# A change to a kernel

A Trainium2 kernel in raw Bass. Each change is traced through the code before it is run; then its result is given, and at the end why.

## The inputs

From the reference program:

~~~python
kernel_name = 'mk_cond_resid_d2_seqx_r2_135c8f'
~~~

The reference program's inputs, by name, type and shape:

~~~text
x: float32 [64, 128, 2048]
itok_B_0_15: int32 [64]
itok_B_78_3631: int32 [64]
L0_cond_weights: float32 [16, 128, 128]
L1_cond_log_dt: float32 [128]
L1_cond_C: float32 [128, 64, 2]
L1_cond_log_A_real: float32 [128, 64]
L1_cond_A_imag: float32 [128, 64]
L1_cond_D: float32 [128]
~~~

## The kernel

This version passes the check below. Parts that the changes do not touch are left out, as marked.

~~~python
import math
from contextlib import ExitStack
import concourse.bass as bass
from concourse import mybir
F32 = mybir.dt.float32
F16 = mybir.dt.float16
I32 = mybir.dt.int32
U8 = mybir.dt.uint8
ALU = mybir.AluOpType
ACT = mybir.ActivationFunctionType
P = 128
NB, H, T = 64, 128, 2048
NC = 16
NM = 64
Q = 256
NJ = T // Q
JJ = 2
NG = NJ // JJ
ROWS = JJ * NB
HT = H // 2
NS = 9
US = 8.0
KS = 256.0
ROUND = 1.5 * 2.0 ** 23
TWO_PI_HI = 6.28125
TWO_PI_LO = 2 * math.pi - TWO_PI_HI
LN2_HI = 0.693359375
LN2_LO = math.log(2.0) - LN2_HI
KROW = 3 * P
MUL, ADD, SUB = ALU.mult, ALU.add, ALU.subtract
TAPS = 30
PIECES = 5
BRIDGE = 9
RUNUP = 20
LENGTHS = 8
TURN = 44
WAVES = 5
XS = 6
STAGES = 4
KEPT, HELD, BOTH = 10, 4, 1
KEPT_PLACES = (8, 9, 4, 5, 6, 7, 0, 1, 2, 3)
SPLIT_FROM = NB - KEPT - HELD
HELD_FROM, BOTH_FROM = NB - HELD, NB - BOTH
RING = 6
EARLY = 16
PAIRS = H // 2
UN = 4
PEELED = 3
LOOPS = (PAIRS - 4 - PEELED + 1) // UN
def ap(t, offset, dims, parts=P, first=0):
    width = 1
    for n in t.shape[1:]:
        width *= n
    return bass.AP(t, offset + first * width, [[width, parts]] + [list(d) for d in dims])
def build(nc, x, cond, length, w_in, log_dt, c_in, log_a, a_im, d_in, out):
    u_dram = nc.dram_tensor("u_scratch", [H, ROWS, NG, Q], F32, kind="Internal")
    k_dram = nc.dram_tensor("k_scratch", [H, 2, KROW], F16, kind="Internal")
    ctx = ExitStack()
    with ctx:
        def sb(name, shape, dt, where=ctx):
            return where.enter_context(nc.sbuf_tensor(name, shape, dt))
        def sem(name):
            return ctx.enter_context(nc.semaphore(name))
        cond_sb = sb("cond_sb", [1, NB], I32)
        len_i = sb("len_i", [P, 1], I32)
        len_f = sb("len_f", [P, NG + 1], F32)
        row_i = sb("row_i", [P, 1], I32)
        row_f = sb("row_f", [P, 1], F32)
        pad = sb("pad", [P, 8], F32)
        d_col = sb("d_col", [P, 1], F32)
        act_in = sb("act_in", [P, 1], F32)
        ident = sb("ident", [P, P], F32)
# ... lines 73 to 80 left out
        w_f = sb("w_f", [P, NC, H], F32, mixing)
        x_f = [sb(f"x_f{i}", [P, T], F32, mixing) for i in range(XS - 2)]
        w_buf = [sb(f"w_buf{i}", [P, H], F32, mixing) for i in range(XS)]
        x_f += [sb(f"x_f{i}", [P, T], F32, mixing) for i in range(XS - 2, XS)]
        stage = [sb(f"stage{i}", [P, JJ, NG, Q], F32, mixing) for i in range(STAGES)]
        mixing.close()
        rows = ExitStack()
        u_row = [sb(f"u_row{i}", [P, 2, NG, Q], F32, rows) for i in range(3)]
        u_t = [sb(f"u_t{i}", [P, 2, 2, 2, NG * ROWS], F16, rows) for i in range(2)]
        sb("rows_pad", [P, (XS - 2) * T + (XS + NC) * H - (3 * 2 * NG * Q + 2 * 4 * NG * ROWS)], F32, rows)
        u_row += [sb("u_row3", [P, 2, NG, Q], F32, rows)]
        u_t += [sb("u_t2", [P, 2, 2, 2, NG * ROWS], F16, rows)]
        kept = [sb(f"kept{i}", [P, NG, Q], F32, rows) for i in range(KEPT)]
        rows.close()
        sb("mixing_bytes", [P, XS * T + (XS + NC) * H + KEPT * NG * Q], F32)
        making = ExitStack()
        waves = sb("waves", [P, 2 * NS + 1, H], F32, making)
# ... lines 98 to 107 left out
        tables = ExitStack()
        st_sb = [sb(f"st_sb{i}", [P, 2, 2, NG * ROWS], F16, tables) for i in range(2)]
        g_x = [sb(f"g_x{i}", [P, 2, Q], F32, tables) for i in range(2)]
        g_y = [sb(f"g_y{i}", [P, 2, Q], F32, tables) for i in range(2)]
        g_sb = [sb(f"g_sb{i}", [P, 2, 2, Q], F16, tables) for i in range(4)]
        gt_sb = [sb(f"gt_sb{i}", [P, 2, 2, 2, P], F16, tables) for i in range(2)]
        lam_sb = [sb(f"lam_sb{i}", [P, 2, 2, 2, NM], F16, tables) for i in range(2)]
        toep = [sb(f"toep{i}", [P, 2, 2, Q], F16, tables) for i in range(4)]
        u_t += [sb("u_t3", [P, 2, 2, 2, NG * ROWS], F16, tables)]
        tables.close()
        sb("making_bytes", [P, 9728 + 2 * NG * Q], F32)
# ... lines 119 to 130 left out
        ring_s = ExitStack()
        ring = [sb(f"ring{i}", [P, NG, Q], F32, ring_s) for i in range(RING)]
        ring_s.close()
        outs = ExitStack()
        x_t = [sb("x_t0", [P, 2, 2, NG * ROWS], F16, outs)]
        o_last = sb("o_sb3", [P, NG, Q], F32, outs)
        x_t += [sb("x_t1", [P, 2, 2, NG * ROWS], F16, outs)]
        o_sb = [sb(f"o_sb{i}", [P, NG, Q], F32, outs) for i in range(3)] + [o_last]
        outs.close()
        sb("shaping_bytes", [P, H * 16 + 256 + NS + 1 + 13 * H + 1 + P + 2 * HT * 16], F32)
        bank = ctx.enter_context(nc.psum_tensor("bank", [P, 8, 512], F32))
        s_in = [sem(f"s_in{i}") for i in range(5)]
        s_const, s_tr, s_dve, s_pool = (sem(n) for n in ("s_const", "s_tr", "s_dve", "s_pool"))
        s_turn, s_wave, s_abs = (sem(n) for n in ("s_turn", "s_wave", "s_abs"))
        s_tab, s_msk, s_zero = (sem(n) for n in ("s_tab", "s_msk", "s_zero"))
        s_km, s_kh, s_kl, s_kd = (sem(n) for n in ("s_km", "s_kh", "s_kl", "s_kd"))
        s_x = [sem(f"s_x{i}") for i in range(XS)]
        s_w = sem("s_w")
        s_mm, s_ev = sem("s_mm"), sem("s_ev")
        s_us = [sem(f"s_us{i}") for i in range(STAGES)]
        s_ring = [sem(f"s_ring{i}") for i in range(RING)]
        s_early, s_late, s_last, s_kept = (sem(n) for n in ("s_early", "s_late", "s_last", "s_kept"))
        s_ev_dve = sem("s_ev_dve")
        s_row = [[sem(f"s_row{i}_{h}") for h in range(2)] for i in range(4)]
        s_store = [sem(f"s_store{i}") for i in range(4)]
        s_t = [sem(f"s_t{i}") for i in range(4)]
        s_ut, s_uh, s_ul = (sem(n) for n in ("s_ut", "s_uh", "s_ul"))
        s_gx, s_gs, s_gh, s_g, s_go, s_lam = (
            sem(n) for n in ("s_gx", "s_gs", "s_gh", "s_g", "s_go", "s_lam"))
        s_gt = [sem(f"s_gt{i}") for i in range(2)]
        s_gturn = sem("s_gturn")
        s_st, s_sth, s_stl = (sem(n) for n in ("s_st", "s_sth", "s_stl"))
        s_xt, s_tz = sem("s_xt"), sem("s_tz")
        s_out, s_y, s_ov = (sem(n) for n in ("s_out", "s_y", "s_ov"))
        block = ctx.enter_context(nc.Block())
        class Chain:
            def __init__(self, eng, s):
                self.eng, self.s, self.n = eng, s, 0
            def __call__(self, ins):
                ins.then_inc(self.s, 1)
                self.n += 1
                self.eng.wait_ge(self.s, self.n)
        def slots(eng, body):
            for c in range(PAIRS + 2):
                body(0, c)
        def has(i, c):
            return not isinstance(i, int) or 0 <= c < PAIRS
        def half_buffer(n, j):
            if n < HELD_FROM:
                return kept[KEPT_PLACES[n - SPLIT_FROM]] if j else ring[(n - SPLIT_FROM) % RING]
            if j:
                return ring[(n - SPLIT_FROM) % RING]
            k = n - HELD_FROM
            t = x_f[XS - HELD // 2 + k // 2]
            return ap(t, k % 2 * NG * Q, [[Q, NG], [1, Q]])
        def split_halves(n):
            return [1] if n < HELD_FROM else [0] if n < BOTH_FROM else [0, 1]
        def wait(eng, s, value):
            if not isinstance(value, int) or value > 0:
                eng.wait_ge(s, value)
        def at(j):
            return (j % NG * JJ + j // NG) * NB
        def state(t, part, j):
            return ap(t, part * NG * ROWS + at(j), [[2 * NG * ROWS, 2], [1, NB]])
        def new_state(j):
            return bank[:, 0:2, at(j - 1):at(j - 1) + NB]
        def store_last(eng, j, v):
            eng.wait_ge(s_ov, 4 * PAIRS - 1 + v)
            dst = bass.AP(out.tensor, (H - 1) * T + j * NG * Q + v * 2 * Q, [[H * T, NB], [1, 2 * Q]])
            eng.dma_start(dst, o_sb[3][j * NB:(j + 1) * NB, 2 * v:2 * v + 2, :].rearrange("p g t -> p (g t)"))\
                .then_inc(s_store[3], 16)
        @block.sync
        def _(sp):
            sp.dma_start(cond_sb[:, :], cond.rearrange("(a b) -> a b", a=1)).then_inc(s_in[3], 16)
            sp.dma_start(w_f[:, :, :], w_in.rearrange("s c d -> c s d")).then_inc(s_in[2], 16)
            def load_x(n):
                wait(sp, s_mm, n - XS + 1)
                sp.dma_start(x_f[n % XS][:, :], x[n, :, :]).then_inc(s_x[n % XS], 16)
            def store_u(n, s):
                dst = bass.AP(u_dram, n * NG * Q, [[ROWS * NG * Q, H], [NB * NG * Q, JJ], [1, NG * Q]])
                sp.dma_start(dst, stage[n % STAGES][:, :, :, :].rearrange("p j a t -> p j (a t)")).then_inc(s, 16)
            def store_half(n, j, first, last, s):
                dst = bass.AP(u_dram, (first * ROWS + j * NB + n) * NG * Q, [[ROWS * NG * Q, last - first], [1, NG * Q]])
                sp.dma_start(dst, half_buffer(n, j)[first:last, :, :].rearrange("p a t -> p (a t)")).then_inc(s, 16)
            load_x(0)
            sp.dma_start(nat[0][:, 0:NM], log_a[:, :]).then_inc(s_in[0], 16)
            sp.dma_start(nat[0][:, NM:P], log_a[:, :]).then_inc(s_in[0], 16)
            sp.dma_start(nat[1][:, 0:NM], a_im[:, :]).then_inc(s_in[0], 16)
            sp.dma_start(nat[1][:, NM:P], a_im[:, :]).then_inc(s_in[0], 16)
            sp.dma_start(nat[2][:, 0:P], c_in.rearrange("h n c -> h (n c)")).then_inc(s_in[0], 16)
            sp.dma_start(nat[2][:, P:2 * P], c_in.rearrange("h n c -> h (n c)")).then_inc(s_in[0], 16)
            sp.dma_start(logs[:, 0, :], log_dt.partition_broadcast(P)).then_inc(s_in[1], 16)
            for n in range(1, XS):
                load_x(n)
            for n in range(NB):
                if 1 <= n <= NB - XS:
                    load_x(n + XS - 1)
                if n == LENGTHS:
                    for j in range(JJ):
                        sp.dma_start(len_i[j * NB:(j + 1) * NB, :], length.rearrange("(b a) -> b a", a=1),
                                     allow_slow_non_contiguous=True).then_inc(s_in[4], 16)
                    sp.dma_start(d_col[:, :], d_in.rearrange("(h a) -> h a", a=1)).then_inc(s_in[4], 16)
                sp.wait_ge(s_ev, 2 * (n + 1) if n < NB - 1 else 2 * NB - 1)
                if n < SPLIT_FROM:
                    store_u(n, s_us[n % STAGES])
                    continue
                for j in range(JJ):
                    if j in split_halves(n):
                        if (n, j) == (NB - 1, 1):
                            sp.wait_ge(s_ev_dve, 1)
                        store_half(n, j, 0, EARLY, s_early)
                for j in range(JJ):
                    if j not in split_halves(n):
                        store_half(n, j, 0, H, s_ring[(n - SPLIT_FROM) % RING])
            def load_u(i, c, h):
                wait(sp, s_ov, 4 * (UN * i + c - 4) + 2 * h + 2)
                sp.dma_start(u_row[c % 4][:, h, :, :].rearrange("p g q -> p (g q)"),
                             bass.AP(u_dram, (2 * (UN * i + c) + h) * (ROWS * NG * Q), [[NG * Q, ROWS], [1, NG * Q]]))\
                    .then_inc(s_row[c % 4][h], 16)
            def load_toeplitz(i, c):
                wait(sp, s_out, 4 * (UN * i + c - 3))
                src = bass.AP(k_dram, (UN * i + c) * (4 * KROW), [[1, P], [KROW, 4], [1, Q]])
                sp.dma_start(toep[c % 4][:, :, :, :].rearrange("p h a t -> p (h a) t"), src)\
                    .then_inc(s_t[c % 4], 16)
            def transpose_g(i, c):
                for lo in (0, NM):
                    sp.dma_start(gt_sb[c % 2][:, :, :, :, lo:lo + NM].rearrange("p h a b m -> p (h a b) m"),
                                 g_sb[c % 4][NM - lo:P - lo, :, :, :].rearrange("p h a t -> p (h a t)"),
                                 transpose=True).then_inc(s_gt[c % 2], 16)
            def store_out(i, c, h):
                o = 2 * (c % 2) + h
                if (c, h) == (PAIRS - 1, 1):
                    for v in range(2):
                        store_last(sp, 0, v)
                    return
                sp.wait_ge(s_ov, 4 * (UN * i + c) + 2 * h + 2)
                for j in range(JJ):
                    dst = bass.AP(out.tensor, (2 * (UN * i + c) + h) * T + j * NG * Q, [[H * T, NB], [1, NG * Q]])
                    sp.dma_start(dst, o_sb[o][j * NB:(j + 1) * NB, :, :].rearrange("p g t -> p (g t)"))\
                        .then_inc(s_store[o], 16)
            for r in range(STAGES):
                sp.wait_ge(s_us[r], 16 * len(range(r, SPLIT_FROM, STAGES)))
            for r in range(RING):
                sp.wait_ge(s_ring[r], 16 * len(range(r, BOTH_FROM - SPLIT_FROM, RING)))
            sp.wait_ge(s_early, 16 * (KEPT + HELD + BOTH))
            load_u(0, 0, 0)
            load_u(0, 0, 1)
            sp.wait_ge(s_kd, 80)
            load_toeplitz(0, 0)
            for h in range(2):
                load_u(0, 1, h)
            load_toeplitz(0, 1)
            def slot(i, c):
                if c == 1:
                    sp.wait_ge(s_late, 16 * HELD)
                if c == EARLY // 2 - 2:
                    sp.wait_ge(s_kept, 16 * KEPT)
                if has(i, c + 2) and c > 0:
                    load_u(i, c + 2, 0)
                if has(i, c + 1) and c > 0:
                    wait(sp, s_st, 7 * (UN * i + c) - 6)
                    sp.sem_inc(s_go, 1)
                    sp.wait_ge(s_g, 4 * (UN * i + c + 2))
                    sp.sem_inc(s_go, 1)
                    transpose_g(i, c + 1)
                if has(i, c - 2):
                    store_out(i, c - 2, 1)
                if c == 0:
                    for n in (NB - 2, NB - 1, NB - 4, NB - 3):
                        store_half(n, 0, EARLY, H, s_late)
                    load_u(i, c + 2, 0)
                if has(i, c + 2):
                    load_u(i, c + 2, 1)
                    load_toeplitz(i, c + 2)
                if c == 0:
                    store_half(NB - 1, 1, EARLY, H, s_last)
                elif c < EARLY // 2 - 2:
                    for n in range(SPLIT_FROM + 2 * c - 2, SPLIT_FROM + 2 * c):
                        store_half(n, 1, EARLY, H, s_kept)
                if has(i, c - 1):
                    store_out(i, c - 1, 0)
# ... lines 312 to 315 left out
        def _(pool):
# ... lines 317 to 337 left out
            PORTIONS = [(h, z) for h in range(2) for z in range(2)]
            def outer(i, c):
                r, n = c % 2, UN * i + c
                wait(pool, s_g, 4 * (n - 1))
                for dst, ta, tb in ((g_x, a_re, b_re), (g_y, a_imt, b_imt)):
# ... lines 343 to 352 left out
            def outer_lo(i, c):
                pool.wait_ge(s_gh, UN * i + c + 1)
                for h, z in PORTIONS:
                    part = slice(z * P, (z + 1) * P)
                    pool.tensor_tensor(out=g_sb[c % 4][:, h, 1, part], in0=g_x[c % 2][:, h, part],
                                       in1=g_sb[c % 4][:, h, 0, part], op=SUB).then_inc(s_g, 1)
            def make_lambda(i, c):
                n = UN * i + c
                wait(pool, s_st, 7 * (n - 1))
                for h, a in PORTIONS:
                    pool.tensor_tensor(out=lam_sb[c % 2][:, h, a, :, :], in0=eyes[:, :, :],
                                       in1=ap(lam_v, 8 * n + 4 * h + 2 * a, [[1, 2], [0, NM]]), op=MUL).then_inc(s_lam, 1)
            def weights(n):
                sel = pool.value_load(cond_sb[0:1, n:n + 1], min_val=0, max_val=NC - 1)
                wait(pool, s_mm, n - XS + 1)
                pool.tensor_tensor(out=w_buf[n % XS][:, :], in0=ap(w_f, sel * H, [[1, H]]), in1=ident[:, :], op=ADD)\
                    .then_inc(s_w, 1)
            do2 = Chain(pool, s_pool)
            pool.wait_ge(s_in[2], 16)
            pool.wait_ge(s_in[3], 16)
            for n in range(NB):
                weights(n)
# ... lines 375 to 382 left out
                if n == TAPS + PIECES + XS:
                    outer_lo(0, 0)
                    outer_lo(0, 1)
                    for k in range(2):
                        pool.wait_ge(s_kl, 2 * k + 2)
                        for part in range(2):
                            dst = bass.AP(k_dram, (2 * HT * k + part) * KROW + P, [[16, 16], [2 * KROW, HT], [1, 16]])
                            pool.dma_start(dst, k_body[k][:, part, :, :]).then_inc(s_kd, 16)
                    pool.wait_ge(s_kl, PIECES)
                    pool.dma_start(k_dram.ap()[:, :, 0:P], k_head[:, :, :]).then_inc(s_kd, 16)
            def slot(i, c):
                if has(i, c + 2):
                    outer(i, c + 2)
                if has(i, c + 1):
                    make_lambda(i, c + 1)
                if has(i, c + 2):
                    outer_lo(i, c + 2)
            slots(pool, slot)
        @block.tensor
        def _(pe):
            pe.wait_ge(s_const, 2)
            for _ in range(RUNUP):
                pe.matmul(bank[:, 0, 0:P], ident[:, :], ident[:, :], start=True, stop=True)
            def taps(piece, b):
                if piece == 0:
                    pe.wait_ge(s_tab, 1)
                if piece < PIECES - 1:
                    for h in range(32):
                        last = pe.matmul(bank[0:16, b, h * 16:(h + 1) * 16], k_lhs[:, 32 * piece + h, :],
                                         b_re[:, 32 * piece + h, :], start=True, stop=True)
                else:
                    last = pe.matmul(bank[:, b, 0:1], c_top[:, :], b_re[:, 0, 0:1], start=True, stop=True)
                last.then_inc(s_km, 1)
            def turned(piece, b):
                c, h = piece // 2, piece % 2
                pe.wait_ge(s_g, 4 * (c + 1))
                for a in range(2):
                    for tb in range(2):
                        k = 2 * a + tb
                        last = pe.matmul(bank[:, b, k * P:(k + 1) * P], g_sb[c][:, h, a, tb * P:(tb + 1) * P],
                                         swap[:, :, :].rearrange("p a m -> p (a m)"), start=True, stop=True)
                last.then_inc(s_gturn, 1)
            for n in range(NB):
                wait(pe, s_ev, 2 * (n - 1))
                if n == 1:
                    pe.wait_ge(s_in[0], 96)
                    srcs = [nat[0][:, 0:P], nat[1][:, 0:P],
                            ap(nat[2], 0, [[P, 2], [2, NM]]), ap(nat[2], 1, [[P, 2], [2, NM]])]
# ... lines 431 to 438 left out
                if 0 <= turn < 4:
                    turned(turn, 4 * (n % 2))
                pe.wait_ge(s_x[n % XS], 16 * (n // XS + 1))
                pe.wait_ge(s_w, n + 1)
                for k in (1, 2, 3, 0):
                    if k == 0 and 0 <= piece < PIECES:
                        pe.wait_ge(s_kl, piece + 1)
                    if k == 0 and 0 <= turn < 4:
                        pe.wait_ge(s_gt[turn // 2], 16 * (turn % 2 + 1))
                    last = pe.matmul(bank[:, 4 * (n % 2) + k, :], w_buf[n % XS][:, :],
                                     x_f[n % XS][:, k * 512:(k + 1) * 512], start=True, stop=True)
                last.then_inc(s_mm, 1)
            def transpose_u(i, c, k):
                q, g, n = k // NG, k % NG, UN * i + c
                if k % 8 == 0:
                    pe.wait_ge(s_row[c % 4][k // 8], 16 * (i + c // 4 + 1))
                if g == 0:
                    wait(pe, s_ul, 4 * n + q - 3)
                h, tb = q // 2, q % 2
                last = pe.transpose(bank[:, 4 + q, g * P:(g + 1) * P],
                                    u_row[c % 4][:, h, g, tb * P:(tb + 1) * P], ident[:, :])
                if g == NG - 1:
                    last.then_inc(s_ut, 1)
            SPLIT = ((0, 0), (1, 0), (0, 1))
            def inputs_to_state(i, c):
                n = UN * i + c
                pe.wait_ge(s_gt[c % 2], 32 * (UN // 2 * i + c // 2 + 1))
                pe.wait_ge(s_ul, 4 * n + 4)
                wait(pe, s_stl, 7 * n)
                for h in range(2):
                    for m, (tb, (a, b)) in enumerate((tb, ab) for tb in range(2) for ab in SPLIT):
                        last = pe.matmul(bank[:, h, 0:(NJ - 1) * NB], gt_sb[c % 2][:, h, a, 1 - tb, :],
                                         u_t[c % 4][:, h, tb, b, 0:(NJ - 1) * NB],
                                         start=(m == 0), stop=(m == 5))
                last.then_inc(s_st, 1)
            def advance(i, c, j):
                n = UN * i + c
                pe.wait_ge(s_lam, 4 * n + 4)
                pe.wait_ge(s_sth, 7 * n + j)
                pe.wait_ge(s_stl, 7 * n + j)
                for h in range(2):
                    for m, (a, b) in enumerate(SPLIT):
                        last = pe.matmul(bank[:, h, at(j):at(j) + NB],
                                         lam_sb[c % 2][:, h, a, :, :].rearrange("p k m -> p (k m)"),
                                         st_sb[c % 2][:, h, b, at(j):at(j) + NB], start=False, stop=(m == 2),
                                         skip_group_check=True)
                last.then_inc(s_st, 1)
            def out_part(i, c, k, between):
                h, gr, n = k // NG, k % NG, UN * i + c
                u, g, t, st = u_t[c % 4], g_sb[c % 4], toep[c % 4], st_sb[c % 2]
                y, col, rows_ = 2 + (k // 2) % 2, (gr % 2) * Q, slice(gr * ROWS, (gr + 1) * ROWS)
                if k == 0:
                    pe.wait_ge(s_tz, n + 1)
                    pe.wait_ge(s_xt, 2 * n + 2)
                if k % 2 == 0:
                    wait(pe, s_y, 4 * n + k // 2 - 1)
                if h == 0:
                    pe.wait_ge(s_sth, 7 * n + NG + gr)
                    pe.wait_ge(s_stl, 7 * n + NG + gr)
                first = True
                for tb in range(2):
                    for a in range(2):
                        for b in range(2 - a):
                            pe.matmul(bank[:, y, col + tb * P + NM:col + Q], u[:, h, tb, a, rows_],
                                      t[:, h, b, NM:Q - tb * P], start=first, stop=False, skip_group_check=True)
                            if first:
                                between(2 * k)
                            first = False
                    for b in range(2):
                        pe.matmul(bank[:, y, col + tb * P:col + tb * P + NM], x_t[c % 2][:, h, tb, rows_],
                                  t[:, h, b, 0:NM], start=False, stop=False, skip_group_check=True)
                for m, (a, b) in enumerate(SPLIT):
                    last = pe.matmul(bank[:, y, col:col + Q], st[:, h, a, gr * ROWS:(gr + 1) * ROWS],
                                     g[:, h, b, :], start=False, stop=(m == 2), skip_group_check=True)
                    if m == 0:
                        between(2 * k + 1)
                if k % 2 == 1:
                    last.then_inc(s_out, 1)
            def work(columns):
                pe.matmul(bank[:, 3, 0:columns], ident[:, :], ap(a_re, 0, [[1, columns]]), start=True, stop=True)
            pe.wait_ge(s_ev, 2 * (NB - 1))
            for _ in range(BRIDGE):
                work(512)
            pe.wait_ge(s_ev, 2 * NB - 1)
            pe.wait_ge(s_ev_dve, 1)
            for k in range(16):
                transpose_u(0, 0, k)
                if k % NG == NG - 1:
                    work(P)
            pe.wait_ge(s_zero, 1)
            def slot(i, c):
                now, before, after = has(i, c), has(i, c - 1), has(i, c + 1)
                def between(k):
                    if after:
                        transpose_u(i, c + 1, k)
                if c == 0:
                    inputs_to_state(i, c)
                    for k in range(8):
                        if 1 <= k <= 6:
                            work(P)
                            work(P)
                            advance(i, c, k)
                        for m in (2 * k - 2, 2 * k - 1) if 1 <= k <= 6 else range(12, 16) if k == 7 else ():
                            between(m)
                    return
                for k in range(8):
                    if k == 2 and now:
                        inputs_to_state(i, c)
                    if before:
                        out_part(i, c - 1, k, between)
                    if now and k >= 2:
                        advance(i, c, k - 1)
            slots(pe, slot)
        @block.scalar
        def _(act):
            act.wait_ge(s_const, 2)
            act.activation(act_in[:, :], ident[:, 0:1], ACT.Copy)
            def waves_of_turns():
                act.wait_ge(s_turn, 1)
                act.activation(waves[:, 0:NS, :], turns, ACT.Sin, scale=6.283185)
                act.activation(waves[:, 2 * NS, :], waves[:, NS, :], ACT.Sin, scale=3.1415925).then_inc(s_abs, 1)
                act.wait_ge(s_abs, 1)
                act.activation(turns, turns, ACT.Abs).then_inc(s_abs, 1)
                act.wait_ge(s_abs, 2)
                act.activation(turns, turns, ACT.Sin, scale=-6.283185, bias=quarter_turn[:, 0:1])\
                    .then_inc(s_wave, 1)
            def taps_hi(piece, b):
                act.wait_ge(s_km, piece + 1)
                half = slice(32 * (piece % 2), 32 * (piece % 2) + 32)
                act.activation(k_body[piece // 2][:, 0, half, :].rearrange("p h a -> p (h a)"),
                               bank[0:16, b, :], ACT.Copy).then_inc(s_kh, 1)
            def g_hi(i, c):
                n = UN * i + c
                act.wait_ge(s_gs, 4 * n + 4)
                wait(act, s_out, 4 * (n - 4))
                act.activation(g_sb[c % 4][:, :, 0, :], g_x[c % 2][:, :, :], ACT.Copy).then_inc(s_gh, 1)
            act.wait_ge(s_const, 12)
            for n in range(NB):
# ... lines 577 to 583 left out
                act.wait_ge(s_mm, n + 1)
                q = n - SPLIT_FROM
                if q < 0:
                    wait(act, s_us[n % STAGES], 16 * (n // STAGES))
                elif q == 0:
                    act.wait_ge(s_kd, 80)
                for j in range(JJ):
                    if q < 0:
                        to = stage[n % STAGES][:, j, :, :]
                    else:
                        to = half_buffer(n, j)
                        if n < HELD_FROM and j == 1 and KEPT_PLACES[q] < 2 * STAGES:
                            r = KEPT_PLACES[q] // 2
                            act.wait_ge(s_us[r], 16 * len(range(r, SPLIT_FROM, STAGES)))
                        if (n, j) == (NB - 1, 1):
                            continue
                        if n >= HELD_FROM or j == 0:
                            if j == (n >= HELD_FROM):
                                wait(act, s_ring[q % RING], 16 * (q // RING))
                    half = bank[:, 4 * (n % 2) + 2 * j:4 * (n % 2) + 2 * j + 2, :]
                    act.activation(to.rearrange("p a (b t) -> p (a b) t", t=P),
                                   half.rearrange("p a (b t) -> p (a b) t", t=P)[:, :, ::-1], ACT.Copy)\
                        .then_inc(s_ev, 1)
                if n == WAVES:
                    waves_of_turns()
# ... lines 609 to 611 left out
            def u_hi(i, c, q):
                n = UN * i + c
                act.wait_ge(s_ut, 4 * n + q + 1)
                if q == 0:
                    wait(act, s_out, 4 * (n - 3))
                act.activation(u_t[c % 4][:, q // 2, q % 2, 0, :], bank[:, 4 + q, :], ACT.Copy, scale=US)\
                    .then_inc(s_uh, 1)
            def fold_toeplitz(i, c):
                act.wait_ge(s_t[c % 4], 16 * (i + c // 4 + 1))
                act.activation(toep[c % 4][0:NM, :, :, 0:NM].rearrange("p h a t -> p (h a) t"),
                               toep[c % 4][NM:P, :, :, 0:NM].rearrange("p h a t -> p (h a) t"), ACT.Copy)\
                    .then_inc(s_tz, 1)
            def state_hi(i, c, j):
                n = UN * i + c
                act.wait_ge(s_st, 7 * n + j)
                if j == 1:
                    wait(act, s_out, 4 * (n - 1))
                act.activation(state(st_sb[c % 2], 0, j), new_state(j), ACT.Copy).then_inc(s_sth, 1)
            def out_evac(i, c, v):
                n = UN * i + c
                o = 2 * (c % 2) + v // 2
                act.wait_ge(s_out, 4 * n + v + 1)
                if v % 2 == 0 and (c >= 2 or not isinstance(i, int)):
                    act.wait_ge(s_store[o], 32 * (UN // 2 * i + c // 2))
                act.activation(o_sb[o][:, 2 * (v % 2):2 * (v % 2) + 2, :].rearrange("p g t -> p (g t)"),
                               bank[:, 2 + v % 2, :], ACT.Copy, scale=1.0 / (US * KS)).then_inc(s_y, 1)
# ... lines 638 to 641 left out
            def slot(i, c):
# ... lines 643 to 646 left out
                for what, of, k in steps if c else first:
                    if (c, what, of, k) == (1, "u", 2, 0):
                        act.wait_ge(s_late, 16 * HELD)
                    if (c, what, of, k) == (2, "o", 1, 2):
                        act.wait_ge(s_last, 16)
# ... lines 652 to 666 left out
        def _(dve):
            do = Chain(dve, s_dve)
            def ts(o, a, s1, s2, op0, op1=None):
                do(dve.tensor_scalar(o, a, s1, s2, op0, op1) if op1 else dve.tensor_scalar(o, a, s1, None, op0))
            def tt(o, a, b, op):
                do(dve.tensor_tensor(out=o, in0=a, in1=b, op=op))
            def stt(o, a, s, b, op0, op1):
                do(dve.scalar_tensor_tensor(out=o, in0=a, scalar=s, in1=b, op0=op0, op1=op1))
            def exponential(o, v, k, r, p, ki):
                ts(r, v, 88.0, -87.0, ALU.min, ALU.max)
                ts(k, r, 1 / math.log(2.0), ROUND, MUL, ADD)
                ts(k, k, ROUND, None, SUB)
                stt(r, k, -LN2_HI, r, MUL, ADD)
                stt(r, k, -LN2_LO, r, MUL, ADD)
                ts(p, r, 1 / 5040, None, MUL)
                for d in (720, 120, 24, 6, 2, 1):
                    stt(p, p, 1 / d, r, ADD, MUL)
                ts(ki, k, 127.0, 2.0 ** 23, ADD, MUL)
                stt(o, p, 1.0, ki.bitcast(F32), ADD, MUL)
            def rsqrt(y, d, t):
                ts(y.bitcast(I32), d.bitcast(I32), -0.5, float(0x5F3759DF), MUL, ADD)
                for _ in range(3):
                    tt(t, y, y, MUL)
                    tt(t, t, d, MUL)
                    ts(t, t, -0.5, 1.5, MUL, ADD)
                    tt(y, y, t, MUL)
            dve.wait_ge(s_tr, 1)
            do(dve.tensor_copy(logs[:, 1, :], bank[:, 4, 0:P]))
            for k, t in enumerate((ai, cr, ci)):
                do(dve.tensor_copy(t[:, :], bank[:, 5 + k, 0:P]))
            dve.wait_ge(s_in[1], 16)
            exponential(exps[:, :, :], logs[:, :, :], *(t[:, :, :] for t in ex), ex_i[:, :, :])
            dt, om, cy, f = exps[:, 0, :], omega[:, :], cycles[:, :], freq[:, :]
# ... lines 700 to 739 left out
            def complex_mul(o_re, o_im, x_re, x_im, y_re, y_im):
                tt(t1, x_re, y_re, MUL)
                tt(t2, x_im, y_im, MUL)
                tt(o_re, t1, t2, SUB)
                tt(t1, x_re, y_im, MUL)
                tt(t2, x_im, y_re, MUL)
                tt(o_im, t1, t2, ADD)
# ... lines 747 to 800 left out
            def product(dst, p1, f1, p2_, f2, op, z0, z, hn):
                for h0 in range(0, H, hn):
                    def v(t, o):
                        return ap(t, h0 * 16 + o, [[16, hn], [1, z]])
                    def fac(t, o):
                        return ap(t, o + h0, [[1, hn], [0, z]])
                    tmp = ap(tmp_t, 0, [[z, hn], [1, z]])
                    tt(v(dst, z0), v(p1, 0), fac(*f1), MUL)
                    tt(tmp, v(p2_, 0), fac(*f2), MUL)
                    tt(v(dst, z0), v(dst, z0), tmp, op)
# ... lines 811 to 817 left out
            for lo, re_at, im_at, sg in ((0, 0, 1, 1.0), (NM, 1, 0, -1.0)):
                part = slice(lo, lo + NM)
                for at, t, s in ((re_at, pw_re, 1.0), (im_at, pw_im, sg)):
                    hi = ap(lam_v, at, [[4, H]], NM, lo)
                    ts(hi, t[part, NS - 1, :], s, None, MUL)
                    stt(ap(lam_v, 2 + at, [[4, H]], NM, lo), t[part, NS - 1, :], s, hi, MUL, SUB)
            dve.sem_inc(s_tab, 1)
            dve.wait_ge(s_in[4], 16 * (JJ + 1))
            do(dve.tensor_copy(len_f[:, NG:NG + 1], len_i[:, :]))
            ts(d_col[:, :], d_col[:, :], KS, KS, MUL, ADD)
            dve.wait_ge(s_msk, 1)
            ts(row_i[:, :], row_i[:, :], NG * Q, None, ALU.bitwise_and)
            do(dve.tensor_copy(row_f[:, :], row_i[:, :]))
            tt(len_f[:, NG:NG + 1], len_f[:, NG:NG + 1], row_f[:, :], SUB)
            for g in range(NG):
                ts(len_f[:, g:g + 1], len_f[:, NG:NG + 1], float(-g * Q), None, ADD)
                ts(mask[:, g, :], mask_i[:, :], len_f[:, g:g + 1], None, ALU.is_ge)
            for piece in range(PIECES - 1):
                dve.wait_ge(s_kh, piece + 1)
# ... lines 837 to 842 left out
            dve.wait_ge(s_km, PIECES)
            tt(k_zero[:, 0:1], bank[:, 4 * ((TAPS + PIECES - 1) % 2), 0:1], d_col[:, :], ADD)
            do(dve.tensor_copy(k_head[:, 0, P - 1:P], k_zero[:, 0:1]))
            tt(k_head[:, 1, P - 1:P], k_zero[:, 0:1], k_head[:, 0, P - 1:P], SUB)
            dve.sem_inc(s_kl, 1)
            dve.wait_ge(s_mm, NB)
            dve.wait_ge(s_ring[(NB - 1 - SPLIT_FROM) % RING], 16 * ((NB - 1 - SPLIT_FROM) // RING))
            dve.tensor_copy(half_buffer(NB - 1, 1).rearrange("p a (b t) -> p (a b) t", t=P),
                            bank[:, 6:8, :].rearrange("p a (b t) -> p (a b) t", t=P)[:, :, ::-1]).then_inc(s_ev_dve, 1)
            def u_lo(i, c, q):
                dve.wait_ge(s_uh, 4 * (UN * i + c) + q + 1)
                t = u_t[c % 4]
                dve.scalar_tensor_tensor(out=t[:, q // 2, q % 2, 1, :], in0=bank[:, 4 + q, :], scalar=US,
                                         in1=t[:, q // 2, q % 2, 0, :], op0=MUL, op1=SUB).then_inc(s_ul, 1)
            def state_lo(i, c, j):
                dve.wait_ge(s_sth, 7 * (UN * i + c) + j)
                dve.tensor_tensor(out=state(st_sb[c % 2], 1, j), in0=new_state(j),
                                  in1=state(st_sb[c % 2], 0, j), op=SUB).then_inc(s_stl, 1)
            def first_half(i, c, part):
                n = UN * i + c
                if part == 0:
                    dve.wait_ge(s_ul, 4 * n + 4)
                    wait(dve, s_out, 4 * (n - 1))
                to = slice(NM, P) if part == 0 else slice(0, NM)
                dve.tensor_copy(x_t[c % 2][to, :, :, :].rearrange("p h b r -> p (h b) r"),
                                u_t[c % 4][NM:P, :, :, part, :].rearrange("p h b r -> p (h b) r")).then_inc(s_xt, 1)
            def overlay(i, c, v):
                dve.wait_ge(s_y, 4 * (UN * i + c) + v + 1)
                at = 4 * (c % 2) + v
                dve.memset(pad[0:1, at:at + 1], 0.0)
                g2 = slice(2 * (v % 2), 2 * (v % 2) + 2)
                dve.copy_predicated(o_sb[2 * (c % 2) + v // 2][:, g2, :].rearrange("p g (b t) -> p (g b) t", t=P),
                                    mask[:, g2, :].rearrange("p g (b t) -> p (g b) t", t=P),
                                    u_row[c % 4][:, v // 2, g2, :].rearrange("p g (b t) -> p (g b) t", t=P)[:, :, ::-1])\
                    .then_inc(s_ov, 1)
            for q in range(3):
                u_lo(0, 0, q)
            first = (("u", 0, 3), ("x", 0, 0), ("x", 0, 1), ("s", 0, 1), ("s", 0, 2), ("s", 0, 3),
                     ("u", 1, 0), ("s", 0, 4), ("s", 0, 5), ("u", 1, 1), ("s", 0, 6), ("u", 1, 2))
            def slot(i, c):
                steps = (("s", c - 1, 7), ("u", c, 3), ("o", c - 2, 3), ("u", c + 1, 0),
                         ("o", c - 1, 0), ("s", c, 1), ("x", c, 0), ("s", c, 2), ("x", c, 1), ("s", c, 3),
                         ("u", c + 1, 1), ("s", c, 4), ("o", c - 1, 1), ("s", c, 5), ("u", c + 1, 2), ("s", c, 6), ("o", c - 1, 2))
                for what, of, k in steps if c else first:
                    if has(i, of):
                        if what == "s":
# ... lines 889 to 891 left out
                        elif what == "x":
                            first_half(i, of, k)
                        else:
                            overlay(i, of, k)
            slots(dve, slot)
_INS = ["x", "itok_B_0_15", "itok_B_78_3631", "L0_cond_weights", "L1_cond_log_dt", "L1_cond_C",
        "L1_cond_log_A_real", "L1_cond_A_imag", "L1_cond_D"]
def kernel(**inputs):
# ... lines 900 to 905 left out
    for name in _INS:
        a = _np.ascontiguousarray(inputs[name])
        arrays[f"in_{name}"] = a
        args.append(nc.dram_tensor(f"in_{name}", a.shape, _mybir.dt.from_np(a.dtype), kind="ExternalInput").ap())
    shape = arrays["in_x"].shape
    args.append(nc.dram_tensor("out_0", shape, _mybir.dt.float32, kind="ExternalOutput").ap())
# ... lines 912 to 915 left out
~~~

## The check

Each version is built for the chip and then run in the instruction-level simulator with its race detector on. The run must end, and the outputs must be finite and agree with the reference within bounds. A version can fail by a data race, a semaphore race, a deadlock, NaN or inf, wrong values, a read of memory that it has not written, or a refusal by the build. The simulator fills memory that was never written with NaN and refuses most reads of bytes that still belong to an earlier tile.

## Change 1, to the kernel above

~~~diff
--- before.py
+++ after.py
@@ -30,7 +30,7 @@
 MUL, ADD, SUB = ALU.mult, ALU.add, ALU.subtract
 TAPS = 30
 PIECES = 5
-BRIDGE = 9
+BRIDGE = 4
 RUNUP = 20
 LENGTHS = 8
 TURN = 44
@@ -150,7 +150,7 @@
         s_us = [sem(f"s_us{i}") for i in range(STAGES)]
         s_ring = [sem(f"s_ring{i}") for i in range(RING)]
         s_early, s_late, s_last, s_kept = (sem(n) for n in ("s_early", "s_late", "s_last", "s_kept"))
-        s_ev_dve = sem("s_ev_dve")
+        s_ev_dve, s_near, s_tail = (sem(n) for n in ("s_ev_dve", "s_near", "s_tail"))
         s_row = [[sem(f"s_row{i}_{h}") for h in range(2)] for i in range(4)]
         s_store = [sem(f"s_store{i}") for i in range(4)]
         s_t = [sem(f"s_t{i}") for i in range(4)]
@@ -222,26 +222,6 @@
             sp.dma_start(logs[:, 0, :], log_dt.partition_broadcast(P)).then_inc(s_in[1], 16)
             for n in range(1, XS):
                 load_x(n)
-            for n in range(NB):
-                if 1 <= n <= NB - XS:
-                    load_x(n + XS - 1)
-                if n == LENGTHS:
-                    for j in range(JJ):
-                        sp.dma_start(len_i[j * NB:(j + 1) * NB, :], length.rearrange("(b a) -> b a", a=1),
-                                     allow_slow_non_contiguous=True).then_inc(s_in[4], 16)
-                    sp.dma_start(d_col[:, :], d_in.rearrange("(h a) -> h a", a=1)).then_inc(s_in[4], 16)
-                sp.wait_ge(s_ev, 2 * (n + 1) if n < NB - 1 else 2 * NB - 1)
-                if n < SPLIT_FROM:
-                    store_u(n, s_us[n % STAGES])
-                    continue
-                for j in range(JJ):
-                    if j in split_halves(n):
-                        if (n, j) == (NB - 1, 1):
-                            sp.wait_ge(s_ev_dve, 1)
-                        store_half(n, j, 0, EARLY, s_early)
-                for j in range(JJ):
-                    if j not in split_halves(n):
-                        store_half(n, j, 0, H, s_ring[(n - SPLIT_FROM) % RING])
             def load_u(i, c, h):
                 wait(sp, s_ov, 4 * (UN * i + c - 4) + 2 * h + 2)
                 sp.dma_start(u_row[c % 4][:, h, :, :].rearrange("p g q -> p (g q)"),
@@ -268,15 +248,54 @@
                     dst = bass.AP(out.tensor, (2 * (UN * i + c) + h) * T + j * NG * Q, [[H * T, NB], [1, NG * Q]])
                     sp.dma_start(dst, o_sb[o][j * NB:(j + 1) * NB, :, :].rearrange("p g t -> p (g t)"))\
                         .then_inc(s_store[o], 16)
-            for r in range(STAGES):
-                sp.wait_ge(s_us[r], 16 * len(range(r, SPLIT_FROM, STAGES)))
+            def first_rows():
+                for r in range(STAGES):
+                    sp.wait_ge(s_us[r], 16 * len(range(r, SPLIT_FROM, STAGES)))
+                for r in range(RING):
+                    sp.wait_ge(s_ring[r], 16 * len(range(r, HELD_FROM - SPLIT_FROM, RING)))
+                sp.wait_ge(s_early, 16 * KEPT)
+                for h in range(2):
+                    for j in range(JJ):
+                        sp.dma_start(u_row[0][j * NB:j * NB + HELD_FROM, h, :, :].rearrange("p g q -> p (g q)"),
+                                     bass.AP(u_dram, (h * ROWS + j * NB) * NG * Q, [[NG * Q, HELD_FROM], [1, NG * Q]]))\
+                            .then_inc(s_row[0][h], 16)
+                sp.wait_ge(s_kd, 80)
+                load_toeplitz(0, 0)
+            def near_rows(n, j):
+                sp.dma_start(u_row[0][j * NB + n:j * NB + n + 1, :, :, :].rearrange("p h g q -> p h (g q)"),
+                             half_buffer(n, j)[0:2, :, :].rearrange("p g q -> p (g q)")).then_inc(s_tail, 16)
+            for n in range(NB):
+                if 1 <= n <= NB - XS:
+                    load_x(n + XS - 1)
+                if n == LENGTHS:
+                    for j in range(JJ):
+                        sp.dma_start(len_i[j * NB:(j + 1) * NB, :], length.rearrange("(b a) -> b a", a=1),
+                                     allow_slow_non_contiguous=True).then_inc(s_in[4], 16)
+                    sp.dma_start(d_col[:, :], d_in.rearrange("(h a) -> h a", a=1)).then_inc(s_in[4], 16)
+                if n == HELD_FROM:
+                    sp.wait_ge(s_w, NB)
+                if n == HELD_FROM + 1:
+                    first_rows()
+                sp.wait_ge(s_ev, 2 * (n + 1) if n < NB - 1 else 2 * NB - 1)
+                if n == NB - 1:
+                    near_rows(n, 0)
+                    sp.wait_ge(s_ev_dve, 1)
+                    near_rows(n, 1)
+                if n < SPLIT_FROM:
+                    store_u(n, s_us[n % STAGES])
+                    continue
+                for j in range(JJ):
+                    if j in split_halves(n):
+                        store_half(n, j, 0, EARLY, s_early if n < HELD_FROM else s_near)
+                for j in range(JJ):
+                    if j not in split_halves(n):
+                        store_half(n, j, 0, H, s_ring[(n - SPLIT_FROM) % RING])
+                if HELD_FROM <= n < NB - 1:
+                    for j in range(JJ):
+                        near_rows(n, j)
             for r in range(RING):
                 sp.wait_ge(s_ring[r], 16 * len(range(r, BOTH_FROM - SPLIT_FROM, RING)))
-            sp.wait_ge(s_early, 16 * (KEPT + HELD + BOTH))
-            load_u(0, 0, 0)
-            load_u(0, 0, 1)
-            sp.wait_ge(s_kd, 80)
-            load_toeplitz(0, 0)
+            sp.wait_ge(s_near, 16 * (HELD + BOTH))
             for h in range(2):
                 load_u(0, 1, h)
             load_toeplitz(0, 1)
@@ -451,7 +470,9 @@
             def transpose_u(i, c, k):
                 q, g, n = k // NG, k % NG, UN * i + c
                 if k % 8 == 0:
-                    pe.wait_ge(s_row[c % 4][k // 8], 16 * (i + c // 4 + 1))
+                    pe.wait_ge(s_row[c % 4][k // 8], 16 * (i + c // 4 + 1 + (c % 4 == 0)))
+                    if (c, k) == (0, 0):
+                        pe.wait_ge(s_tail, 16 * JJ * HELD)
                 if g == 0:
                     wait(pe, s_ul, 4 * n + q - 3)
                 h, tb = q // 2, q % 2
@@ -463,9 +484,9 @@
             def inputs_to_state(i, c):
                 n = UN * i + c
                 pe.wait_ge(s_gt[c % 2], 32 * (UN // 2 * i + c // 2 + 1))
-                pe.wait_ge(s_ul, 4 * n + 4)
                 wait(pe, s_stl, 7 * n)
                 for h in range(2):
+                    pe.wait_ge(s_ul, 4 * n + 2 * h + 2)
                     for m, (tb, (a, b)) in enumerate((tb, ab) for tb in range(2) for ab in SPLIT):
                         last = pe.matmul(bank[:, h, 0:(NJ - 1) * NB], gt_sb[c % 2][:, h, a, 1 - tb, :],
                                          u_t[c % 4][:, h, tb, b, 0:(NJ - 1) * NB],
@@ -483,18 +504,15 @@
                                          st_sb[c % 2][:, h, b, at(j):at(j) + NB], start=False, stop=(m == 2),
                                          skip_group_check=True)
                 last.then_inc(s_st, 1)
-            def out_part(i, c, k, between):
+            def taps_part(i, c, k, between):
                 h, gr, n = k // NG, k % NG, UN * i + c
-                u, g, t, st = u_t[c % 4], g_sb[c % 4], toep[c % 4], st_sb[c % 2]
+                u, t = u_t[c % 4], toep[c % 4]
                 y, col, rows_ = 2 + (k // 2) % 2, (gr % 2) * Q, slice(gr * ROWS, (gr + 1) * ROWS)
                 if k == 0:
                     pe.wait_ge(s_tz, n + 1)
                     pe.wait_ge(s_xt, 2 * n + 2)
                 if k % 2 == 0:
                     wait(pe, s_y, 4 * n + k // 2 - 1)
-                if h == 0:
-                    pe.wait_ge(s_sth, 7 * n + NG + gr)
-                    pe.wait_ge(s_stl, 7 * n + NG + gr)
                 first = True
                 for tb in range(2):
                     for a in range(2):
@@ -507,6 +525,10 @@
                     for b in range(2):
                         pe.matmul(bank[:, y, col + tb * P:col + tb * P + NM], x_t[c % 2][:, h, tb, rows_],
                                   t[:, h, b, 0:NM], start=False, stop=False, skip_group_check=True)
+            def states_part(i, c, k, between):
+                h, gr, n = k // NG, k % NG, UN * i + c
+                g, st = g_sb[c % 4], st_sb[c % 2]
+                y, col = 2 + (k // 2) % 2, (gr % 2) * Q
                 for m, (a, b) in enumerate(SPLIT):
                     last = pe.matmul(bank[:, y, col:col + Q], st[:, h, a, gr * ROWS:(gr + 1) * ROWS],
                                      g[:, h, b, :], start=False, stop=(m == 2), skip_group_check=True)
@@ -514,6 +536,16 @@
                         between(2 * k + 1)
                 if k % 2 == 1:
                     last.then_inc(s_out, 1)
+            def out_part(i, c, k, between):
+                h, gr, n = k // NG, k % NG, UN * i + c
+                if h == 0:
+                    pe.wait_ge(s_sth, 7 * n + NG + gr)
+                    pe.wait_ge(s_stl, 7 * n + NG + gr)
+                if c > 0 or k >= NG:
+                    taps_part(i, c, k, between)
+                else:
+                    between(2 * k)
+                states_part(i, c, k, between)
             def work(columns):
                 pe.matmul(bank[:, 3, 0:columns], ident[:, :], ap(a_re, 0, [[1, columns]]), start=True, stop=True)
             pe.wait_ge(s_ev, 2 * (NB - 1))
@@ -535,8 +567,11 @@
                     inputs_to_state(i, c)
                     for k in range(8):
                         if 1 <= k <= 6:
-                            work(P)
-                            work(P)
+                            if k <= NG:
+                                taps_part(i, c, k - 1, lambda m: None)
+                            else:
+                                work(P)
+                                work(P)
                             advance(i, c, k)
                         for m in (2 * k - 2, 2 * k - 1) if 1 <= k <= 6 else range(12, 16) if k == 7 else ():
                             between(m)
~~~

### Trace

**Step 1. Hunks in order.**
- `BRIDGE` goes from 9 to 4: fewer filler matmuls in bank 3.
- New semaphores: `s_near`, `s_tail`.
- The sync mixing loop moves below the helper functions. It gains `first_rows()` (loads into `u_row[0]`, `s_row[0][h]`, `toep[0]`), `near_rows` (SBUF to SBUF, `s_tail`), a wait on `s_w`, and `s_near` for the late stores.
- `load_u(0,0,h)` goes; the final waits become `s_ring` and `s_near`.
- `transpose_u`: the `s_row` target gets +1 for `c % 4 == 0`, plus a wait on `s_tail`.
- `inputs_to_state`: the `s_ul` wait is split per h.
- `out_part` is split into `taps_part` and `states_part` (banks 2 and 3).
- PE slot 0: `taps_part(i, c, k - 1, ...)` for k = 1..4 replaces the `work(P)` pairs; `work(P)` twice stays for k = 5, 6.

**Step 2. Is `u_row[0]` free when `first_rows` writes it?** In the `mixing` layout `w_f` takes 16*128 = 2048 floats at the base. `u_row[0]` takes 2*4*256 = 2048 floats at the same base. The readers of `w_f` are the Pool `weights(n)`, 64 of them. At n = 60 the queue runs `sp.wait_ge(s_w, NB)`. `weights(63)` needs `s_mm` 58, which needs x up to 57, and all loads to x[63] are issued by n = 58. That line closes both reuse and deadlock.

**Step 3. Counts.** `s_early` now gets only n = 50..59, ten stores, 160 = 16*KEPT. `s_near` gets n = 60, 61, 62 once and n = 63 twice: 5*16 = 80 = 16*(HELD+BOTH). `s_tail` gets 4 images times 2 halves: 128 = 16*JJ*HELD. `s_row[0][h]` gets two DMAs, 32. PE waits for 16*(0+0+1+1) = 32 at c = 0 and for 48 at c = 4, after one further load. At c = 60 the target is 16*17 = 272 = 32 + 15*16. All agree.

**Step 4. Are all rows of `u_row[0]` filled?** `first_rows` covers partitions j*64 to j*64+59. `near_rows` covers j*64+n for n = 60..63, taking partitions 0 and 1 of the half buffer as h = 0 and 1. For n = 63, j = 1, `sp.wait_ge(s_ev_dve, 1)` stands before the copy. The destination is [1, 2, 1024] and the source [2, 1024]: equal element counts, and the destination steps partitions in dim 0 only. Whether the builder demands equal rank is not shown; the Trainium skill does not say.

**Step 5. What did the old waits before `load_u(0,0,0)` guard?** Image 62 has q = 12, so its j = 1 half lies in `ring[0]`, read by `store_half(62, 1, 0, H, s_ring[0])`. `x_t[0]` has 2*2*512 fp16 = 4096 B and opens the `outs` stack on the base that `ring[0]` had, also 4096 B. DVE `first_half(0, 0, part)` writes `x_t[0]` after `s_ul` 4. That chain goes back to PE's waits for `s_row[0]` 32 and `s_tail` 128, neither of which covers this store. Formerly the sync queue waited for all `s_ring` totals before loading `u_row[0]`. Now `first_rows` is issued earlier and the final `s_ring` waits come later. The DMA page of the Trainium skill says completion is not FIFO per issuing engine, so `near_rows(63, ...)` finishing does not prove the store's reads finished on all engines. A possible write-after-read race remains, though the store is issued well ahead of the DVE write.

**Step 6. The same question for `x_f[4]`.** `near_rows(60, 0)` reads its first half. `u_row[3]` occupies it, and `load_u(0, 3, 0)` in sync slot 1 has no `s_ov` wait (4*(3-4)+2 is negative), only `s_late`. No `s_tail` wait stands on that queue. The read side is issued long before and later stores from the same buffer complete first, so this is weaker than step 5.

**Step 7. `inputs_to_state`.** Before h = 0 the wait is `s_ul` 4n+2, covering q = 0, 1; before h = 1 it is 4n+4. `u_t[:, h, tb]` has q = 2h+tb. Closed.

**Step 8. `taps_part` in slot 0: which banks?** `y = 2 + (k // 2) % 2`, `col = (gr % 2) * Q`:
- part 0: bank 2, columns 0..255
- part 1: bank 2, columns 256..511
- part 2: bank 3, columns 0..255
- part 3: bank 3, columns 256..511

Parts 0..3 run at slot k = 1, 2, 3, 4. The `s_y` waits are for -1 and 0, hence skipped. `s_tz` 1 and `s_xt` 2 do not depend on later PE work, and DVE does both "x" steps before its first "s" step. No deadlock appears here.

**Step 9. Can the partial sums survive until `states_part` in slot 1?** Each `taps_part` opens with `start=first`, i.e. True. The old order finished a group's taps and states before the next group opened in the bank. Now part 0 is left unfinished when part 1 starts in bank 2. The PSUM page of the Trainium skill says the first-matmul flag clears the written bits of the whole 2 KiB bank in the quadrants written. After part 1 starts, the bits of columns 0..255 are clear. `states_part(0)` then issues `start=False` at m = 0 on `bank[:, 2, 0:256]`: it overwrites, and the taps of part 0 are lost. Part 1 keeps its own bits and is right. Part 3 does the same to part 2 in bank 3.

**Step 10. And the remaining `work(P)` calls?** `work` is `pe.matmul(bank[:, 3, 0:columns], ident..., start=True, stop=True)`. At k = 5 and 6, after parts 2 and 3 are in bank 3, it runs four times on columns 0..127. It replaces the data of part 2 there with values of `a_re`, and clears the bits of all 512 columns before setting those of 0..127. In slot 1, `states_part(2)` adds states onto that filler in columns 0..127 and overwrites 128..255; `states_part(3)` overwrites 256..511, losing its taps. PE order is fixed, so this happens on every schedule. The values are finite, since `a_re` has been written.

**Step 11. Does anything mask the damage?** In slot 1, `if c > 0 or k >= NG` is false for k = 0..3, so the taps are not recomputed. `out_evac` copies banks 2 and 3 to `o_sb` for channel 0. `overlay` replaces only positions chosen by the length mask, so the others keep wrong sums in groups 0, 2 and 3. The taps contain the D term and the local convolution, so the loss is not small.

**Step 12. Weighing.** Steps 9 and 10 are certain: channel 0 comes out finite and wrong on every schedule. The missing `s_ring` ordering of step 5 is a possible race that could be reported earlier, and the rank mismatch in `near_rows` is an open question. The forecast is wrong values, with a data race as the runner-up.

Verdict before the run: it gives wrong values (chance of passing: 4 in 100).

### Result

The version failed with a data race.

~~~text
RaceCondition: Single-core race (core 0)
WRITE(x_t0) without proper synchronization with prior op READ(ring0) that updates s_ring0 to 48, but this WRITE only waited on s_ring0 >= 32. The prior op is SDMA packets on HWDGE queue of SP (qSPDynamicHW) engines 0,1,2,3,4,5,6,7,8,9,10,11,12,13,14,15 (#160 on engine 0).
Prior Instruction I-346 :  SP DMACopy out=[dt.float32@u_scratch_set+129024:[[131072, 128], [1, 1024]]] in=[dt.float32@ring0_set:[[1024, 128], [1, 1024]]] queue=qSPDynamicHW mode=Copy oob_is_err=True cce_op=AluOpType.bypass single_packet=False ant_dge_precooked=True  update:S[s_ring0]+=16
Current Instruction I-21680 : DVE TensorCopy wait:S[s_ul]>=4 out=[dt.float16@x_t0_set+131072:[[2048, 64], [1, 2048]]] in=[dt.float16@u_t0_set+262144:[[4096, 64], [1024, 4], [1, 512]]]  update:S[s_xt]++1
~~~

## Trying a fix

Step 5 found this race: image 62's third `s_ring[0]` store brings `s_ring0` to 48, while DVE's write of `x_t0` knows only 32. `first_half` must wait for 48. Step 6's missing `s_tail` wait on sync is the same slip. Steps 9 and 10 still stand and need one `start` per bank and no filler behind parts 2 and 3.

~~~diff
--- before.py
+++ after.py
@@ -303,4 +303,5 @@
                 if c == 1:
                     sp.wait_ge(s_late, 16 * HELD)
+                    sp.wait_ge(s_tail, 16 * JJ * HELD)
                 if c == EARLY // 2 - 2:
                     sp.wait_ge(s_kept, 16 * KEPT)
@@ -519,5 +520,6 @@
                         for b in range(2 - a):
                             pe.matmul(bank[:, y, col + tb * P + NM:col + Q], u[:, h, tb, a, rows_],
-                                      t[:, h, b, NM:Q - tb * P], start=first, stop=False, skip_group_check=True)
+                                      t[:, h, b, NM:Q - tb * P], start=first and k % 2 == 0, stop=False,
+                                      skip_group_check=True)
                             if first:
                                 between(2 * k)
@@ -568,6 +570,6 @@
                     for k in range(8):
                         if 1 <= k <= 6:
-                            if k <= NG:
-                                taps_part(i, c, k - 1, lambda m: None)
+                            if k not in (3, 4):
+                                taps_part(i, c, k - 1 if k < 3 else k - 3, lambda m: None)
                             else:
                                 work(P)
@@ -899,4 +901,6 @@
                     dve.wait_ge(s_ul, 4 * n + 4)
                     wait(dve, s_out, 4 * (n - 1))
+                    if c == 0:
+                        dve.wait_ge(s_ring[0], 16 * len(range(0, BOTH_FROM - SPLIT_FROM, RING)))
                 to = slice(NM, P) if part == 0 else slice(0, NM)
                 dve.tensor_copy(x_t[c % 2][to, :, :, :].rearrange("p h b r -> p (h b) r"),
~~~

Three stores raise `s_ring[0]`, so 48 is its total, and none waits for DVE. `x_t[1]` and the `o_sb` buffers follow the loads of `load_u(0, 1, h)`, which wait for every `s_ring` total; the last store out of `ring[1]`, under `o_sb[3]`, raises `s_last`, for which ACT waits. Part 0 clears bank 2 once. The filler at k = 3 and 4 precedes parts 2 and 3 in bank 3. The main risks are a left-out ACT order that folds `toep[0]` too late, giving a deadlock, and another reuse hidden so far. Passing is more likely than not. Chance of passing: 77 in 100.

The patched version passed the check.

The run confirms that the race is gone and that the ACT order lets part 0, which alone waits for `s_tz`, run at k = 1; that order was a guess at left-out lines. The patched version was not run on a chip. No run tested the `s_tail` wait, the `start` term or the moved filler alone. Parts 2 and 3 now start two steps later. That step 6 is "the same slip" is not shown. Before `load_u(0, 3, 0)` the sync queue already waited for the full `s_late` count. Its stores were issued after the `near_rows` copies from `x_f[4]` and use all 16 engines, and each engine's increment lands only after that engine's earlier writes. "None waits for DVE" is false: `act.wait_ge(s_kd, 80)` before image 50 rests on DVE's `s_kl`, raised before `first_half`.

## Why change 1 failed

Only the full completion count proves a transfer done, and completion is not FIFO per issuing engine: the Trainium skill's DMA page. In the passing kernel the sync queue waited for every `s_ring` total before `load_u(0, 0, 0)`, which put DVE's write behind the third store. By that page's rule for k, a two-row `near_rows` copy uses 2 engines and the store 16. A chip has the same hole and could store overwritten bytes; not run.

The trace in hindsight. Step 5 found the exact pair and the missing wait, but called it only "a possible write-after-read race", leaning on the store being issued "well ahead of the DVE write". Its own citation denies that issue order is completion order, and the race detector asks for an ordering, not for a close finish. Step 12 then ranked it below wrong values. Comparing `HELD_FROM - SPLIT_FROM` with `BOTH_FROM - SPLIT_FROM` for ring 0 would have shown that the order was missing on every schedule.

Steps 9 and 10 read the code rightly by the PSUM page. Step 12 went further and made their effect a certain failure of the check, and step 11 assumed, without the bounds, that the loss would exceed them. The failing run stopped at the race, before any output was compared, and the patched version mends both places together with the race. So neither run shows whether the check would have rejected those lines. By the PSUM page the loss on a chip stands; not run.

To carry over. When a load is moved ahead of a completion wait, list every later access that relied on that wait through the load, including writes to overlaid buffers, and compare the semaphore totals. A missing order found this way ranks as a race even if the earlier transfer was issued long before.
